# A change to a kernel

A Trainium2 kernel in raw Bass. Each change is traced through the code before it is run; then its result is given, and at the end why.

## The inputs

From the reference program:

~~~python
kernel_name = 'mk_flamingo_gated_d2_seqx_r4_aa1a4b'
~~~

The reference program's inputs, by name, type and shape:

~~~text
x: float32 [8, 112, 256]
ctx_1024: float32 [8, 375, 256]
mask_Bx1xSxS2_ik1: int32 [8, 1, 112, 375]
mask_BxSxS2_bk1: bool [8, 112, 375]
g_xattn: float32 [2]
g_ffn: float32 [2]
L0_xattn_Wq: float32 [256, 256]
L0_xattn_bq: float32 [256]
L0_xattn_Wk: float32 [256, 256]
L0_xattn_bk: float32 [256]
L0_xattn_Wv: float32 [256, 256]
L0_xattn_bv: float32 [256]
L0_xattn_Wo: float32 [256, 256]
L0_ffn_Ws1: float32 [256, 1024]
L0_ffn_bs1: float32 [1024]
L0_ffn_Ws2: float32 [512, 256]
L0_ffn_bs2: float32 [256]
L0_ffn_We1: float32 [12, 256, 1536]
L0_ffn_be1: float32 [12, 1536]
L0_ffn_We2: float32 [12, 768, 256]
L0_ffn_be2: float32 [12, 256]
L0_ffn_Wr: float32 [256, 12]
L0_ffn_br: float32 [12]
L1_xattn_Wq: float32 [256, 256]
L1_xattn_Wk: float32 [256, 256]
L1_xattn_Wv: float32 [256, 256]
L1_xattn_Wo: float32 [256, 256]
L1_ffn_Wp: float32 [256, 256]
L1_ffn_bp: float32 [256]
L1_ffn_We: float32 [8, 256, 256]
L1_ffn_be: float32 [8, 256]
L1_ffn_Vg: float32 [8, 256, 64]
~~~

## The kernel

This version passes the check below. Parts that the changes do not touch are left out, as marked.

~~~python
from contextlib import ExitStack
import concourse.bass as bass
from concourse import mybir
F32 = mybir.dt.float32
F32R = mybir.dt.float32r
BF16 = mybir.dt.bfloat16
I32 = mybir.dt.int32
U32 = mybir.dt.uint32
U8 = mybir.dt.uint8
ALU = mybir.AluOpType
ACT = mybir.ActivationFunctionType
AX = mybir.AxisListType
B = 8
S = 112
# ... lines 15 to 20 stand in the diff
DH = D // H
G = 4
SCALE = float(DH) ** -0.5
EPS = 1e-5
NEG1 = -1e30
FAR = 3e38
NQ = 4
HQ = H // NQ
# ... lines 29 to 34 left out
SLOT = 128
# ... lines 36 to 42 left out
EP = E1 // 2
# ... lines 44 to 53 left out
def constants():
# ... lines 55 to 58 left out
    for h in range(HQ):
        for a in range(2):
            c[64 * a + h * DH:64 * a + (h + 1) * DH, C_HEADQ + h] = 1
    for g in range(G):
        for j in range(4):
            row = C_SPREAD + (g // 2) * 128 + 32 * j + (g % 2) * DH
            c[4 * g + j, row:row + DH] = 1
# ... lines 66 to 70 left out
def above(eng, sem, value):
    if not isinstance(value, int) or value > 0:
        eng.wait_ge(sem, value)
def hold(eng, sem, value, passed):
    if not isinstance(value, int) or value > 0:
        eng.wait_ge(sem, value)
        eng.sem_inc(passed, 1)
def pairs(eng, body, n=B // 2):
# ... lines 79 to 94 left out
class Memory:
# ... lines 96 to 98 left out
    def open_phase(self, nc):
        self.spent, self.live = self.live, (ExitStack(), [])
        stack, handles = self.live
        def sem(name):
            handles.append(stack.enter_context(nc.semaphore(name)))
            return handles[-1]
# ... lines 105 to 112 left out
def build(nc, d, phases=6):
    with ExitStack() as ctx:
        def sb(name, shape, dt=F32, stack=ctx):
            return stack.enter_context(nc.sbuf_tensor(name, shape, dt))
# ... lines 117 to 125 left out
        m.gates = sb("gates", [128, 4])
# ... lines 127 to 131 left out
        m.ctxT = sb("ctxT", [128, 2, KD, KEYS])
        m.xe_last = sb("xe_last", [128, 4 * S])
        m.bank = [ctx.enter_context(nc.psum_tensor(f"bank{i}", [128, 512], F32)) for i in range(8)]
        m.passed = ctx.enter_context(nc.semaphore("passed"))
        m.ctx_in = [ctx.enter_context(nc.semaphore(f"ctx{u}_in")) for u in range(2)]
        m.kv_done, m.kv_copied = ctx.enter_context(nc.semaphore("kv_done")), ctx.enter_context(nc.semaphore("kv_copied"))
        m.kh_done, m.kl_done, m.v_zero = (ctx.enter_context(nc.semaphore(n)) for n in ("ctx_kh_done", "ctx_kl_done", "ctx_v_zero"))
# ... lines 139 to 150 stand in the diff
                m.pos = sb("pos", [S, 2, B], U32, kv)
                m.first_tile = sb("first_tile", [1, E0 + 2], I32, kv)
                m.first_tiles = sb("first_tiles", [1, E0 // 2], I32, kv)
                m.xg_d = nc.dram_tensor("xg", [((1 << TB) + 2) * SLOT, D], F32, kind="Internal").ap()
                m.keys_d = nc.dram_tensor("keys", [B, 2, D, KEYS], F32, kind="Internal").ap()
                m.queries_d = nc.dram_tensor("queries", [2, D, B * S], F32, kind="Internal").ap()
# ... lines 157 to 166 left out
        else:
            with nc.semaphore("x_out") as x_out, nc.Block() as block:
# ... lines 169 to 174 left out
def load_expert_first(eng, d, m, e, u):
    w1_in = m.expert_in[0]
    src = d["L0_ffn_We1"][e:e + 1] if isinstance(e, int) else d["L0_ffn_We1"][bass.ds(e, 1)]
    eng.dma_start(m.w1[:, u, :, :], src.rearrange("a (k p) n -> p (a k) n", p=128)).then_inc(w1_in[u], 16)
def load_expert_rest(eng, d, m, e, u):
# ... lines 180 to 182 left out
    eng.dma_start(m.b1[:, u, :], of(d["be1T"]).rearrange("a p n -> (a p) n")).then_inc(b1_in[u], 16)
    eng.dma_start(m.w2[:, u, :, :], of(d["L0_ffn_We2"]).rearrange("a (k p) n -> p (a k) n", p=128)).then_inc(w2_in[u], 16)
    eng.dma_start(m.b2[:, u, :], of(d["L0_ffn_be2"]).rearrange("a n -> (a n)").partition_broadcast(128)).then_inc(b2_in[u], 16)
def load_context(sp, d, m, b, u):
    hold(sp, m.kv_done, 4 * (b - 1), m.passed)
    src = d["ctxT"][b:b + 1] if isinstance(b, int) else d["ctxT"][bass.ds(b, 1)]
    sp.dma_start(m.ctxT[:, u, :, :], src.rearrange("a (k p) n -> p (a k) n", p=128)).then_inc(m.ctx_in[u], 16)
def project_context(pe, m, b, banks):
    u = b % 2
    pe.wait_ge(m.ctx_in[u], 8 * (b - u) + 16)
    for part in range(4):
        bank = banks[part]
        if part < 2:
            above(pe, m.kv_copied, 2 * (b - 1) + part + 1)
            for t in ((0, 1) if part == 0 else (2,)):
                for k in range(KD):
                    mm = pe.matmul(bank[:KW, (t % 2) * D:(t % 2 + 1) * D], m.ctxT[:, u, k, t * KW:(t + 1) * KW],
                                   m.wv1[:, k, :], start=k == 0, stop=k == KD - 1)
        else:
            above(pe, m.kl_done, 2 * (b - 1) + part - 1)
            for k in range(KD):
                mm = pe.matmul(bank[:, 0:KEYS], m.wk1[:, k, (part - 2) * 128:(part - 1) * 128], m.ctxT[:, u, k, :],
                               start=k == 0, stop=k == KD - 1)
        mm.then_inc(m.kv_done, 1)
def copy_context(act, m, b, banks):
    u = b % 2
    if b == 0:
        act.wait_ge(m.v_zero, 1)
    for part in range(2):
        ts = slice(0, 2) if part == 0 else slice(2, 3)
        n = (ts.stop - ts.start) * D
        act.wait_ge(m.kv_done, 4 * b + part + 1)
        dst = m.v[:, b, ts.start * H // 2:ts.stop * H // 2, 0::2, :]
        act.activation(dst, banks[part][:KW, 0:n].rearrange("p (i a r) -> p i a r", a=2, r=DH), ACT.Copy).then_inc(m.kv_copied, 1)
    above(act, m.keys_out[u], 8 * (b - u))
    for k in range(KD):
        act.wait_ge(m.kv_done, 4 * b + 3 + k)
        act.activation(m.khl[:, u, 0, k, :], banks[2 + k][:, 0:KEYS], ACT.Copy).then_inc(m.kh_done, 1)
def low_context(dve, m, b, banks):
    u = b % 2
    for k in range(KD):
        dve.wait_ge(m.kh_done, KD * b + k + 1)
        dve.tensor_tensor(m.khl[:, u, 1, k, :], banks[2 + k][:, 0:KEYS], m.khl[:, u, 0, k, :].bitcast(F32),
                          ALU.subtract).then_inc(m.kl_done, 1)
def store_keys(sp, m, b):
    u = b % 2
    sp.wait_ge(m.kl_done, KD * (b + 1))
    sp.dma_start(m.keys_d[b].rearrange("a (k p) n -> p (a k) n", p=128),
                 m.khl[:, u, :, :, :].rearrange("p a k n -> p (a k) n").bitcast(F32)).then_inc(m.keys_out[u], 16)
def normalise_rows(dve, m, row_stat, row_mv, row_dev, row_rstd, rows_done, x_loaded=None):
# ... lines 233 to 242 left out
    for t in range(B):
        dve.tensor_scalar(m.xn[:, t, :], m.x[:, t, :], m.mv[:, t, 0:1], m.rstd[:, t:t + 1],
                          ALU.subtract, ALU.mult).then_inc(rows_done, 1)
# ... lines 246 to 255 left out
def copy_turned(act, m, banks, turned, turned_copied):
    for t in range(B):
        act.wait_ge(turned, t + 1)
        act.activation(m.xT[:, :, t * S:(t + 1) * S], banks[t % 2][:, 0:KD * S].rearrange("p (k n) -> p k n", k=KD),
                       ACT.Copy).then_inc(turned_copied, 1)
def silu_attention_phase(nc, d, m):
    sem = m.open_phase(nc)
    with ExitStack() as ctx:
        def sb(name, shape, dt=F32):
            return ctx.enter_context(nc.sbuf_tensor(name, shape, dt))
# ... lines 266 to 270 left out
        ks = sb("ks0", [128, 2, NQ, KEYS], F32R)
# ... lines 272 to 274 left out
        qd = sb("qd0", [128, 2, 2, NQ, HQ, S], F32R)
# ... lines 276 to 287 left out
        row_stat, row_mv, row_dev, row_rstd, rows_done, turned, turned_copied = (sem(n) for n in
# ... lines 289 to 291 left out
        ks_in = [sem("ks_in0"), sem("ks_in1")]
# ... lines 293 to 298 left out
        with nc.Block() as block:
            @block.sync
            def _(sp):
# ... lines 302 to 309 left out
                def stack_low(b, u):
                    hold(sp, kl_done, KD * (b + 1), m.passed)
                    sp.dma_start(ks[64:128, u, 0::2, :].bitcast(F32), kl[0:64, u, :, :].bitcast(F32)).then_inc(ks_in[u], 16)
                    sp.dma_start(ks[0:64, u, 1::2, :].bitcast(F32), kl[64:128, u, :, :].bitcast(F32)).then_inc(ks_in[u], 16)
# ... lines 314 to 320 left out
                for u in range(2):
                    sp.wait_ge(ks_in[u], 32 * (B // 2))
# ... lines 323 to 325 left out
            def _(pool):
                pool.memset(v[:], 0.0).then_inc(v_zero, 1)
                pool.dma_start(wo[:], d["L0_xattn_WoT"].rearrange("(k p) n -> p k n", p=128)).then_inc(wo_in, 16)
                def spread_low(b, u):
                    for g in range(NQ):
                        above(pool, score_done, C * (b - 1))
                        q = q2[:, 1, g, b * S:(b + 1) * S] if isinstance(b, int) else q2[:, 1, g, bass.ds(b * S, S)]
                        pool.tensor_tensor(qd[:, u, 1, g, :, :], spread_over(q, 1, HQ),
                                           spread_over(m.const[:, C_HEADQ:C_HEADQ + HQ], 2, S), ALU.mult).then_inc(qdl_done, 1)
# ... lines 335 to 349 left out
            def _(act):
# ... lines 351 to 362 left out
                def high_keys(b, u):
                    for k in range(KD):
                        act.wait_ge(k_done, KD * b + k + 1)
                        for a in range(2):
                            rows = slice(64 * a, 64 * a + 64)
# ... lines 368 to 378 left out
                act.activation(m.gates[:], m.graw[:], ACT.Tanh).then_inc(gates_done, 1)
# ... lines 380 to 398 left out
            def _(dve):
# ... lines 400 to 411 left out
                def mask_chunks(b, u, g):
                    for t in range(KT):
                        slot = attn[:, (g * KT + t) % AR, :, :]
                        dve.wait_ge(silu_done, C * b + g * KT + t + 1)
                        dve.tensor_tensor(slot, slot, spread_over(keep[:, u, t, :], 1, 4), ALU.mult).then_inc(attn_done, 1)
                def low_keys(b, u):
                    for k in range(KD):
                        dve.wait_ge(kh_done, KD * b + k + 1)
                        for a in range(2):
                            rows = slice(64 * a, 64 * a + 64)
# ... lines 422 to 427 left out
                for n in range(2 * NQ):
# ... lines 429 to 432 left out
                    dve.scalar_tensor_tensor(out=q2[:, 1, n % NQ, half], in0=m.bank[n % 3][:, 0:4 * S], scalar=bq[:, n % NQ:n % NQ + 1],
                                             in1=q2[:, 0, n % NQ, half].bitcast(F32), op0=ALU.add, op1=ALU.subtract).then_inc(ql_copied, 1)
                turn_mask(0, 0)
                dve.wait_ge(gates_done, 1)
                def residual(b):
                    dve.wait_ge(proj_done, b + 1)
                    xb = at(m.x, b).rearrange("p a n -> p (a n)")
                    dve.scalar_tensor_tensor(out=xb, in0=m.bank[7][:S, 0:D], scalar=m.gates[:S, 0:1], in1=xb,
                                             op0=ALU.mult, op1=ALU.add).then_inc(x_done, 1)
# ... lines 442 to 460 left out
            def _(pe):
# ... lines 462 to 483 left out
                pe.wait_ge(turned_copied, B)
# ... lines 485 to 496 left out
                def scores(b, u, g):
                    if g == 0:
                        pe.wait_ge(ks_in[u], 16 * (b - u) + 32)
# ... lines 500 to 546 left out
def route_phase(nc, d, m):
    sem = m.open_phase(nc)
    wr, br, ws1, bs1, ws2, bs2, ys, wts, pos, xg_d = m.wr, m.br, m.ws1, m.bs1, m.ws2, m.bs2, m.ys, m.wts, m.pos, m.xg_d
    with ExitStack() as ctx:
        def sb(name, shape, dt=F32):
            return ctx.enter_context(nc.sbuf_tensor(name, shape, dt))
# ... lines 553 to 563 left out
        run = sb("run", [128, B + 1, E0])
        three = sb("three", [1, E0 // 2])
        over, tiles = sb("over", [128, E0, THR]), sb("tiles", [128, E0])
# ... lines 567 to 569 left out
        row_stat, row_mv, row_dev, row_rstd, rows_done, turned, turned_copied = (sem("r" + n) for n in
            ("row_stat", "row_mv", "row_dev", "row_rstd", "rows_done", "turned", "turned_copied"))
# ... lines 572 to 576 left out
        with nc.Block() as block:
            @block.sync
            def _(sp):
# ... lines 580 to 586 left out
                for b in range(2):
                    store_keys(sp, m, b)
                sp.wait_ge(scattered, 16 * 2 * B)
                load_slots(sp, m, 0)
            @block.gpsimd
# ... lines 592 to 597 stand in the diff
                for t in range(B):
                    for c in range(2):
                        pool.indirect_dma_start(out=xg_d, out_offset=bass.IndirectOffsetOnAxis(ap=pos[:, c, t:t + 1], axis=0),
# ... lines 601 to 603 left out
            def _(act):
                deviations(act, m, row_mv, row_dev)
                copy_context(act, m, 0, m.bank[2:6])
                copy_turned(act, m, m.bank[0:2], turned, turned_copied)
                copy_context(act, m, 1, m.bank[2:6])
# ... lines 609 to 617 left out
            def _(dve):
# ... lines 619 to 627 left out
                low_context(dve, m, 0, m.bank[2:6])
                dve.wait_ge(logit_done, 1)
                then(dve.tensor_tensor(logit[:], m.bank[7][:S, 0:B * E0].rearrange("p (t e) -> p t e", t=B),
                                       spread_over(br[:], 1, B), ALU.add))
                then(dve.tensor_scalar(logit[:], logit[:], 1.0 / TAU, None, ALU.mult))
# ... lines 633 to 643 left out
                dve.tensor_tensor(both[:], hot[:, 0, :, :], hot[:, 1, :, :], ALU.add).then_inc(both_done, 1)
                low_context(dve, m, 1, m.bank[2:6])
                dve.wait_ge(ex_done, 1)
                then(dve.tensor_scalar(den[:], ex[:], 1.0, None, ALU.add))
                then(dve.reciprocal(wts[:, 0, :], den[:]))
                then(dve.tensor_tensor(wts[:, 1, :], ex[:], wts[:, 0, :], ALU.mult))
# ... lines 650 to 673 left out
                for n in range(2 * SM):
                    dve.wait_ge(gelu_done, n + 1)
                    dve.scalar_tensor_tensor(out=act_s[:, n % SM, (n // SM) * 4 * S:(n // SM + 1) * 4 * S],
                                             in0=m.bank[2 + 2 * (n % 2)][:, 0:4 * S], scalar=bs1[:, n % SM:n % SM + 1],
                                             in1=gel[:, n % 2, :], op0=ALU.add, op1=ALU.mult).then_inc(act_done, 1)
                for t in range(B):
                    dve.wait_ge(y_done, t + 1)
                    dve.tensor_tensor(ys[:, t, :], m.bank[t % 2][:S, 0:D], bs2[:], ALU.add).then_inc(y_copied, 1)
            @block.tensor
            def _(pe):
                project_context(pe, m, 0, m.bank[2:6])
                transpose_rows(pe, m, m.bank[0:2], rows_done, turned, turned_copied)
                pe.wait_ge(turned_copied, B)
# ... lines 687 to 719 left out
def load_slots(eng, m, j):
    rows = m.xg_d[j * SLOT:(j + 1) * SLOT, :] if isinstance(j, int) else m.xg_d[bass.ds(j * SLOT, SLOT), :]
    eng.dma_start(m.xg[:], rows).then_inc(m.rows_in, 16)
def turn_slots(pe, m, j):
    pe.wait_ge(m.rows_in, 16 * j + 16)
    above(pe, m.turned_copied, j)
# ... lines 726 to 728 left out
def copy_turned_slots(act, m, j):
    act.wait_ge(m.turned, j + 1)
    act.activation(m.xgT[:], m.bank[3][:, 0:KD * SLOT].rearrange("p (k n) -> p k n", k=KD), ACT.Copy).then_inc(m.turned_copied, 1)
    load_slots(act, m, j + 1)
def expert_phase(nc, d, m):
    sem = m.open_phase(nc)
    with ExitStack() as ctx:
        def sb(name, shape, dt=F32):
            return ctx.enter_context(nc.sbuf_tensor(name, shape, dt))
        C = HM // 2
        gel, act_e = sb("gel_e", [128, C, 2, SLOT]), sb("act_e", [128, HM, SLOT])
        y, none = sb("y_rows", [128, D]), sb("no_rows", [128, D])
# ... lines 741 to 745 left out
        def experts(eng, expert, tile, after=None):
            def pair(i, more):
                three = eng.value_load(m.first_tiles[0:1, bass.ds(i, 1)], min_val=0, max_val=(1 << 3 * TB) - 1)
                bounds = [three & (1 << TB) - 1, (three >> TB) & (1 << TB) - 1, three >> 2 * TB]
                for u in range(2):
                    expert(i, u)
                    with eng.Fori(bounds[u], bounds[u + 1]) as j:
# ... lines 753 to 755 left out
            with eng.Fori(0, E0 // 2 - 1) as i:
                pair(i, True)
            pair(E0 // 2 - 1, False)
        with nc.Block() as block:
            @block.sync
            def _(sp):
                sp.sem_inc(y_out, 16)
                load_context(sp, d, m, 2, 0)
                load_context(sp, d, m, 3, 1)
# ... lines 765 to 767 left out
                experts(sp, lambda i, u: None, store, lambda i, u: load_expert_rest(sp, d, m, 2 * i + u + 2, u))
            @block.gpsimd
            def _(pool):
# ... lines 771 to 779 stand in the diff
            def _(act):
                def gelus(j, u):
                    for c in range(C):
                        act.wait_ge(h_done, C * j + c + 1)
                        act.wait_ge(act_done, C * j + c + 1)
# ... lines 785 to 794 left out
            def _(dve):
                dve.sem_inc(act_done, C)
                dve.sem_inc(y_copied, 1)
                def multiply(j, u):
                    for c in range(C):
                        dve.wait_ge(gelu_done, C * j + c + 1)
                        dve.wait_ge(y_done, j + 1)
                        for i in range(2):
                            ins = dve.scalar_tensor_tensor(out=act_e[:, 2 * c + i, :], in0=m.bank[c][:, i * SLOT:(i + 1) * SLOT],
                                                           scalar=m.b1[:, u, 2 * c + i:2 * c + i + 1], in1=gel[:, c, i, :],
                                                           op0=ALU.add, op1=ALU.mult)
# ... lines 806 to 808 left out
                    dve.tensor_tensor(y[:], m.bank[4][:, 0:D], m.b2[:, u, :], ALU.add).then_inc(y_copied, 1)
# ... lines 810 to 814 left out
            def _(pe):
                pe.sem_inc(y_done, 1)
                def tile(j, u):
                    pe.wait_ge(m.turned_copied, j + 1)
# ... lines 819 to 837 left out
    m.close_phase()
def soft_attention_phase(nc, d, m):
    sem = m.open_phase(nc)
# ... lines 841 to 849 stand in the diff
        oT = sb("oT1", [128, 2, KD, S])
        maskr = sb("maskr1", [S, 2, KEYS], U8)
        bias = sb("bias1", [S, 2, KEYS])
        PR = 5
        sm = m.xn[:].rearrange("p t n -> p (t n)")[:, 0:PR * KEYS].rearrange("p (r n) -> p r n", r=PR)
        p = m.ys[:].rearrange("p t n -> p (t n)")[:, 0:PR * KEYS].rearrange("p (r n) -> p r n", r=PR)
        TR = 8
        pT = sb("pT", [KW, TR, KT, S])
        least = sb("least", [S, PR])
# ... lines 859 to 869 stand in the diff
            ("bias_done", "score_done", "max_done", "exp_done"))
        pT_done, pT_copied, pTa_copied, pv_done = sem("pT_done1"), sem("pT_copied1"), sem("pTa_copied1"), sem("pv_done1")
        rinv_done, rT_done, rT_copied, rb_done, norm_done = (sem(n + "1") for n in
# ... lines 873 to 882 left out
        first = [flat[1][:, q * 4 * S:(q + 1) * 4 * S] for q in range(EP)]
        second = [flat[0][:, KD * E1 * R1:KD * E1 * R1 + 4 * S], m.xe_last[:]] + [
            ap[:].rearrange("p k n -> p (k n)")[:, 0:4 * S] for ap in (m.wk1, m.wv1)]
        m.xe = [first, second]
        m.vd = [f[:, i * 2 * D:(i + 1) * 2 * D].rearrange("p (a n) -> p a n", a=2) for f in flat[2:] for i in range(2)]
        vg_in, vd_zero, vd_in, xe_done, xe_copied = (sem(n) for n in ("vg_in", "vd_zero", "vd_in", "xe_done", "xe_copied"))
        stat2, mv2, dev2, rstd2, rows2, turned2, turned2_copied = (sem("g" + n) for n in
            ("row_stat", "row_mv", "row_dev", "row_rstd", "rows_done", "turned", "turned_copied"))
        HB = B // 2
        AH = sorted((h - TL) % H for h in (0, 2, 4, 6, 8, 9, 10, 12, 14))
        def wait_probs_copied(eng, b, h):
            if h < 0:
                b, h = b - 1, h + H
            if isinstance(b, int) and b < 0:
                return
            if h in AH:
# ... lines 899 to 904 stand in the diff
                def read_keys(b):
                    u = b % 2
                    sp.wait_ge(m.keys_out[u], 8 * (b - u) + 16)
                    for c in range(4):
                        sp.dma_start(ks[32 * c:32 * c + 32, u, :, 0:KEYS].bitcast(F32),
                                     m.keys_d[b, c % 2].rearrange("(i r) n -> r i n", r=32)).then_inc(ks_in[u], 16)
# ... lines 911 to 913 left out
                    sp.dma_start(maskr[:, u, :], d["mask1"][b]).then_inc(mask_in[u], 16)
                def store_queries(half):
                    sp.wait_ge(ql_copied, KD * (half + 1))
# ... lines 917 to 949 stand in the diff
                sp.wait_ge(vd_zero, EP)
                for e in range(E1):
                    a = e % 2
# ... lines 953 to 955 left out
            def _(pool):
                end = pool.value_load(m.first_tile[0:1, E0:E0 + 1], min_val=1, max_val=ET)
                hold(pool, m.y_out, 16 * end + 16, m.passed)
                for t in range(B):
                    for c in range(2):
# ... lines 961 to 967 stand in the diff
                    pool.wait_ge(mask_in[u], 8 * (b - u) + 16)
                    above(pool, max_done, H * (b - 1))
                    pool.tensor_scalar(bias[:, u, :], maskr[:, u, :], 0.0, NEG1, ALU.is_gt, ALU.mult).then_inc(bias_done, 1)
                for t in range(B):
# ... lines 972 to 977 stand in the diff
                for b in range(2, B):
                    turn_mask(b)
            @block.scalar
            def _(act):
                def half_rows_deviations(half):
                    act.wait_ge(row_mv, HB * (half + 1))
                    ts = slice(HB * half, HB * (half + 1))
                    act.activation(m.dev[:, ts], m.mv[:, ts, 1], ACT.Sqrt, bias=m.const[:S, C_EPS:C_EPS + 1]).then_inc(row_dev, 1)
                def half_turned(half):
                    for t in range(HB * half, HB * (half + 1)):
                        act.wait_ge(turned, t + 1)
                        act.activation(m.xT[:, :, t * S:(t + 1) * S], m.bank[t % 2][:, 0:KD * S].rearrange("p (k n) -> p k n", k=KD),
                                       ACT.Copy).then_inc(turned_copied, 1)
                def high_queries(half):
# ... lines 992 to 1009 stand in the diff
                def copy_probs(b, h):
                    n = H * b + h
                    act.wait_ge(pT_done, n + 1)
# ... lines 1013 to 1015 left out
                def batch(b, u):
                    for h in range(H):
                        n = H * b + h
                        if (h - TL) % H in AH and (h >= TL or not known(b, 0)):
                            copy_probs(b if h >= TL else b - 1, (h - TL) % H)
# ... lines 1021 to 1028 left out
                for h in range(TL):
                    if (h - TL) % H in AH:
                        copy_probs(B - 1, H - TL + h)
                turn_sums(B - 1, 1)
                def half_deviations(half):
                    act.wait_ge(mv2, HB * (half + 1))
                    ts = slice(HB * half, HB * (half + 1))
                    act.activation(m.dev[:, ts], m.mv[:, ts, 1], ACT.Sqrt, bias=m.const[:S, C_EPS:C_EPS + 1]).then_inc(dev2, 1)
                half_deviations(0)
                for half in range(2):
                    for t in range(HB * half, HB * (half + 1)):
# ... lines 1040 to 1045 left out
                        act.activation(m.xe[half][q], m.bank[2 + n % 2][:, 0:4 * S], ACT.Copy).then_inc(xe_copied, 1)
                        if n == 0:
                            half_deviations(1)
            @block.vector
# ... lines 1050 to 1064 stand in the diff
                def normalise_half(half):
                    dve.wait_ge(row_dev, half + 1)
                    ts = slice(HB * half, HB * (half + 1))
                    dve.reciprocal(m.rstd[:, ts], m.dev[:, ts]).then_inc(row_rstd, 1)
                    dve.wait_ge(row_rstd, half + 1)
                    for t in range(HB * half, HB * (half + 1)):
                        dve.tensor_scalar(m.xn[:, t, :], m.x[:, t, :], m.mv[:, t, 0:1], m.rstd[:, t:t + 1],
                                          ALU.subtract, ALU.mult).then_inc(rows_done, 1)
                def low_queries(half):
                    for k in range(KD):
                        dve.wait_ge(qh_copied, KD * half + k + 1)
# ... lines 1076 to 1099 stand in the diff
                    dve.wait_ge(score_done, n + 1)
                    dve.tensor_tensor_reduce(sm[:, n % PR, :], m.bank[n % 3][:S, 0:KEYS], bias[:, u, :], -SCALE, FAR,
                                             ALU.add, ALU.min, least[:, n % PR:n % PR + 1]).then_inc(max_done, 1)
                def copy_probs(b, h):
                    n = H * b + h
# ... lines 1105 to 1107 left out
                def invert_sums(b, u):
                    dve.wait_ge(exp_done, H * (b + 1))
# ... lines 1110 to 1113 left out
                def divide(b, u):
                    dve.wait_ge(rb_done, b + 1)
                    dve.wait_ge(o_copied, b + 1)
                    dve.tensor_tensor(oT[:, u, :, :], m.bank[7][:, 0:KD * S].rearrange("p (c n) -> p c n", c=KD), oT[:, u, :, :],
                                      ALU.mult).then_inc(norm_done, 1)
                def residual(b, u):
                    dve.wait_ge(proj_done, b + 1)
                    xb = at(m.x, b).rearrange("p a n -> p (a n)")
                    dve.scalar_tensor_tensor(out=xb, in0=m.bank[7][:S, 0:D], scalar=m.gates[:S, 1:2], in1=xb,
                                             op0=ALU.mult, op1=ALU.add).then_inc(x_done, 1)
                def batch(b, u):
                    dve.wait_ge(bias_done, b + 1)
                    for h in range(H):
                        n = H * b + h
                        maximum(b, u, h)
                        if (h - TL) % H not in AH and (h >= TL or not known(b, 0)):
                            copy_probs(b if h >= TL else b - 1, (h - TL) % H)
# ... lines 1131 to 1141 left out
                for h in range(TL):
                    if (h - TL) % H not in AH:
                        copy_probs(B - 1, H - TL + h)
                invert_sums(B - 1, 1)
                copy_out(B - 1, 1)
                def half_stats(half):
                    dve.wait_ge(x_done, B if half else HB)
                    for t in range(HB * half, HB * (half + 1)):
                        dve.bn_stats(m.stat[:, t, :], m.x[:, t, :]).then_inc(stat2, 1)
                    for t in range(HB * half, HB * (half + 1)):
                        dve.wait_ge(stat2, t + 1)
                        dve.bn_aggr(m.mv[:, t, :], m.stat[:, t, :]).then_inc(mv2, 1)
                def half_rows(half):
                    dve.wait_ge(dev2, half + 1)
                    ts = slice(HB * half, HB * (half + 1))
                    dve.reciprocal(m.rstd[:, ts], m.dev[:, ts]).then_inc(rstd2, 1)
                    dve.wait_ge(rstd2, half + 1)
                    for t in range(HB * half, HB * (half + 1)):
                        dve.tensor_scalar(m.xn[:, t, :], m.x[:, t, :], m.mv[:, t, 0:1], m.rstd[:, t:t + 1],
                                          ALU.subtract, ALU.mult).then_inc(rows2, 1)
# ... lines 1162 to 1168 left out
            def _(pe):
                def turn_rows(half):
                    for t in range(HB * half, HB * (half + 1)):
                        pe.wait_ge(rows_done, t + 1)
                        above(pe, turned_copied, t - 1)
# ... lines 1174 to 1176 left out
                def project_queries(half):
                    pe.wait_ge(turned_copied, HB * (half + 1))
                    above(pe, ql_copied, KD * half)
                    for c in range(KD):
                        for k in range(KD):
# ... lines 1182 to 1205 stand in the diff
                    n = H * b + h
                    pe.wait_ge(exp_done, n + 1)
                    wait_probs_copied(pe, b, h - 3)
# ... lines 1209 to 1211 left out
                def values(b, u, g):
# ... lines 1213 to 1218 left out
                    for t in range(KT):
                        for j in range(4):
                            h = 4 * g + j
                            mm = pe.matmul(ovbank[32 * j:32 * j + 2 * DH, (g // 2) * S:(g // 2 + 1) * S],
                                           m.v[:, b, t * H // 2 + 4 * (g // 2) + j, g % 2:g % 2 + 2, :], pT[:, h % TR, t, :],
                                           start=g % 2 == 0 and t == 0, stop=g % 2 == 1 and t == KT - 1, tile_position=(0, 32 * j))
                    mm.then_inc(pv_done, 1)
                def turn_sums(b, u):
                    pe.wait_ge(rinv_done, b + 1)
                    above(pe, x_done, b)
                    pe.transpose(m.bank[7][:H, 0:S], rinv[:, u, :], m.ident[:S, :S]).then_inc(rT_done, 1)
                def spread_sums(b, u):
                    pe.wait_ge(rT_copied, b + 1)
                    for c in range(KD):
                        mm = pe.matmul(m.bank[7][:, c * S:(c + 1) * S], m.const[:H, C_SPREAD + c * 128:C_SPREAD + (c + 1) * 128],
# ... lines 1234 to 1241 left out
                def batch(b, u):
                    first = known(b, 0)
                    for h in range(H):
                        scores(b, u, h)
                        if h >= TL or not first:
                            turn_probs(b if h >= TL else b - 1, (h - TL) % H)
                        if h in (1, 5) and not first:
# ... lines 1249 to 1251 left out
                        if not first:
# ... lines 1253 to 1269 left out
                for half in range(2):
# ... lines 1271 to 1276 left out
                    pe.wait_ge(turned2_copied, HB * (half + 1))
# ... lines 1278 to 1287 left out
def gated_phase(nc, d, m):
    sem = m.open_phase(nc)
    with ExitStack() as ctx:
        def sb(name, shape, dt=F32):
            return ctx.enter_context(nc.sbuf_tensor(name, shape, dt))
# ... lines 1293 to 1305 left out
        over, overb, onesb = sb("over1", [S, B, E1]), sb("overb", [S, B, E1], BF16), sb("ones1", [S, S], BF16)
# ... lines 1307 to 1325 left out
        with nc.Block() as block:
# ... lines 1327 to 1367 left out
            def _(dve):
# ... lines 1369 to 1431 left out
                dve.tensor_tensor(w9[:, :, 0:E1], fw[:], spread_over(rinv[:], 2, E1), ALU.mult).then_inc(w_done, 1)
                dve.wait_ge(w_done, 1)
                n = 0
                for t in range(B):
# ... lines 1436 to 1445 left out
                    dve.scalar_tensor_tensor(out=m.x[:, t, :], in0=acc[:, t % 2, :], scalar=m.gates[:S, 3:4], in1=m.x[:, t, :],
                                             op0=ALU.mult, op1=ALU.add).then_inc(tile_done, 1)
# ... lines 1448 to 1528 left out
~~~

## The check

Each version is built for the chip and then run in the instruction-level simulator with its race detector on. The run must end, and the outputs must be finite and agree with the reference within bounds. A version can fail by a data race, a semaphore race, a deadlock, NaN or inf, wrong values, a read of memory that it has not written, or a refusal by the build. The simulator fills memory that was never written with NaN and refuses most reads of bytes that still belong to an earlier tile.

## Change 1, to the kernel above

~~~diff
--- before.py
+++ after.py
@@ -15,6 +15,7 @@
 D = 256
 KD = D // 128
 KEYS = 375
+EVEN = KEYS + KEYS % 2
 KT = 3
 KW = KEYS // KT
 H = 16
@@ -139,12 +140,15 @@
         m.keys_out = [ctx.enter_context(nc.semaphore(f"keys{u}_out")) for u in range(2)]
         m.rows_in, m.turned, m.turned_copied = (ctx.enter_context(nc.semaphore(n)) for n in ("slots_in", "slots_turned", "slots_copied"))
         m.later_in = ctx.enter_context(nc.semaphore("later_in"))
+        m.pad_zero, m.ks_first, m.qd_first = (ctx.enter_context(nc.semaphore(n)) for n in ("ks_pad_zero", "ks_first", "qd1_first"))
+        m.shared_added = ctx.enter_context(nc.semaphore("shared_added"))
         m.expert_in = [[ctx.enter_context(nc.semaphore(f"{n}{u}_in")) for u in range(2)] for n in ("w1_", "b1_", "w2_", "b2_")]
         m.ident = m.const[:, C_ID:C_ID + 128]
         silu_attention_phase(nc, d, m)
         if phases > 1:
             with ExitStack() as kv:
                 m.khl = sb("khl", [128, 2, 2, KD, KEYS], F32R, kv)
+                m.ks = sb("ks1", [128, 2, H // 2, EVEN], F32R, kv)
                 m.v = sb("v", [KW, B, KT * H // 2, 3, DH], F32, kv)
                 m.ys = sb("ys", [S, B, D], F32, kv)
                 m.wts = sb("wts", [S, 2, B], F32, kv)
@@ -592,6 +596,7 @@
             def _(pool):
                 m.clear_spent(pool)
                 pool.memset(m.v[:, :, :, 1, :], 0.0).then_inc(m.v_zero, 1)
+                pool.memset(m.ks[:, :, :, KEYS:EVEN].bitcast(F32), 0.0).then_inc(m.pad_zero, 1)
                 pool.memset(zeros[:], 0.0).then_inc(zero_done, 1)
                 pool.wait_ge(zero_out, 16 * (XROWS // ZR))
                 pool.wait_ge(pos_done, 1)
@@ -771,9 +776,22 @@
                 m.clear_spent(pool)
                 pool.memset(none[:], 0.0).then_inc(none_done, 1)
                 pool.wait_ge(none_done, 1)
+                for t in range(B):
+                    pool.tensor_scalar(m.ys[:, t, :], m.ys[:, t, :], m.gates[:S, 2:3], None, ALU.mult).then_inc(m.shared_added, 1)
+                pool.tensor_scalar(m.wts[:], m.wts[:], m.gates[:S, 2:3], None, ALU.mult).then_inc(m.shared_added, 1)
+                for t in range(B):
+                    pool.wait_ge(m.shared_added, t + 1)
+                    pool.tensor_tensor(m.x[:, t, :], m.ys[:, t, :], m.x[:, t, :], ALU.add).then_inc(m.shared_added, 1)
                 end = pool.value_load(m.first_tile[0:1, E0:E0 + 1], min_val=1, max_val=ET)
                 with pool.Fori(end, ET + 1) as j:
                     pool.dma_start(m.y_d[bass.ds(j * SLOT, SLOT), :], none[:]).then_inc(none_out, 16)
+                for b in range(2):
+                    pool.wait_ge(m.keys_out[b], 16)
+                    for c in range(4):
+                        pool.wait_ge(m.turned_copied, 4 * b + c + 2)
+                        pool.dma_start(m.ks[32 * c:32 * c + 32, b, :, 0:KEYS].bitcast(F32),
+                                       m.keys_d[b, c % 2].rearrange("(i r) n -> r i n", r=32)).then_inc(m.ks_first, 16)
+                pool.wait_ge(m.ks_first, 128)
                 spare = pool.value_load(m.first_tile[0:1, E0 + 1:E0 + 2], min_val=1, max_val=ET + 1)
                 pool.wait_ge(none_out, 16 * spare)
             @block.scalar
@@ -841,9 +859,7 @@
     with ExitStack() as ctx:
         def sb(name, shape, dt=F32):
             return ctx.enter_context(nc.sbuf_tensor(name, shape, dt))
-        EVEN = KEYS + KEYS % 2
-        PAIRS = H // 2
-        ks = sb("ks1", [128, 2, PAIRS, EVEN], F32R)
+        ks = m.ks
         qs = sb("qs1", [128, 2, KD, B * S], F32R)
         qd = sb("qd1", [128, 2, H, S], F32R)
         yg = sb("yg", [S, 2, B, D])
@@ -859,11 +875,11 @@
         rsum, rinv = sb("hsum", [S, 2, H]), sb("hinv", [S, 2, H])
         rT = m.xe_last[:H, 0:2 * S].rearrange("p (u n) -> p u n", u=2)
         got = [sem(f"got{t}") for t in range(B)]
-        added, ready = sem("added"), sem("x_ready")
+        added = sem("added")
         row_stat, row_mv, row_dev, row_rstd, rows_done, turned, turned_copied = (sem(n + "1") for n in
             ("row_stat", "row_mv", "row_dev", "row_rstd", "rows_done", "turned", "turned_copied"))
         q_done, qh_copied, ql_copied, queries_out = (sem(n + "1") for n in ("q_done", "qh_copied", "ql_copied", "queries_out"))
-        pad_zero, qd_zero = sem("pad_zero1"), sem("qd_zero1")
+        qd_zero = sem("qd_zero1")
         ks_in, qd_in = [sem("ks1_in0"), sem("ks1_in1")], [sem("qd1_in0"), sem("qd1_in1")]
         mask_in = [sem("mask1_in0"), sem("mask1_in1")]
         bias_done, score_done, max_done, exp_done = (sem(n + "1") for n in
@@ -899,6 +915,14 @@
                 eng.wait_ge(pTa_copied, len(AH) * b + AH.index(h) + 1)
             else:
                 eng.wait_ge(pT_copied, (H - len(AH)) * b + len([i for i in range(h + 1) if i not in AH]))
+        def read_queries(eng, b, parts, landed):
+            u = b % 2
+            eng.wait_ge(queries_out, 16 * (b // HB + 1))
+            for c in parts:
+                rows = m.queries_d[c // 2, :, b * S:(b + 1) * S].rearrange("(i a r) n -> a r i n", a=2, r=DH)
+                for a in range(2):
+                    first = 32 * c + DH * a
+                    eng.dma_start(qd[first:first + DH, u, a::2, :].bitcast(F32), rows[a]).then_inc(landed, 16)
         with nc.Block() as block:
             @block.sync
             def _(sp):
@@ -917,33 +941,25 @@
                     cols = slice(half * 4 * S, (half + 1) * 4 * S)
                     sp.dma_start(m.queries_d.rearrange("a (k p) n -> p (a k) n", p=128)[:, :, cols],
                                  qs[:].rearrange("p a k n -> p (a k) n")[:, :, cols].bitcast(F32)).then_inc(queries_out, 16)
-                def read_queries(b):
-                    u = b % 2
-                    sp.wait_ge(queries_out, 16 * (b // 4 + 1))
-                    for c in range(4):
-                        rows = m.queries_d[c // 2, :, b * S:(b + 1) * S].rearrange("(i a r) n -> a r i n", a=2, r=DH)
-                        for a in range(2):
-                            first = 32 * c + DH * a
-                            sp.dma_start(qd[first:first + DH, u, a::2, :].bitcast(F32), rows[a]).then_inc(qd_in[u], 16)
+                load_context(sp, d, m, 4, 0)
+                store_keys(sp, m, 2)
+                sp.wait_ge(got[0], 32)
                 for b in range(2):
-                    read_keys(b)
                     read_mask(b)
-                for b in range(2, 5):
-                    load_context(sp, d, m, b + 2, b % 2)
-                    store_keys(sp, m, b)
+                for b in range(5, B):
+                    load_context(sp, d, m, b, b % 2)
+                    store_keys(sp, m, b - 2)
                 store_queries(0)
                 sp.wait_ge(qd_zero, 1)
-                for b in range(2):
-                    read_queries(b)
-                load_context(sp, d, m, 7, 1)
-                store_keys(sp, m, 5)
+                read_queries(sp, 0, (0, 1), qd_in[0])
+                read_queries(sp, 1, range(4), qd_in[1])
                 store_keys(sp, m, 6)
+                store_keys(sp, m, 7)
                 store_queries(1)
-                store_keys(sp, m, 7)
                 for b in range(2, B):
                     sp.wait_ge(score_done, H * (b - 1))
                     read_keys(b)
-                    read_queries(b)
+                    read_queries(sp, b, range(4), qd_in[b % 2])
                     read_mask(b)
                 sp.wait_ge(m.kv_done, 4 * B)
                 sp.dma_start(m.vg, d["VgT"].rearrange("(k p) n -> p k n", p=128)).then_inc(vg_in, 16)
@@ -961,7 +977,6 @@
                         pool.indirect_dma_start(out=yg[:, c, t, :], out_offset=None, in_=m.y_d[0:(ET + 1) * SLOT, :],
                                                 in_offset=bass.IndirectOffsetOnAxis(ap=m.pos[:, c, t:t + 1], axis=0)).then_inc(got[t], 16)
                 pool.memset(qd[:].bitcast(F32), 0.0).then_inc(qd_zero, 1)
-                pool.memset(ks[:, :, :, KEYS:EVEN].bitcast(F32), 0.0).then_inc(pad_zero, 1)
                 m.clear_spent(pool)
                 def turn_mask(b):
                     u = b % 2
@@ -972,6 +987,8 @@
                     pool.wait_ge(got[t], 32)
                 for b in range(2):
                     turn_mask(b)
+                pool.wait_ge(qd_zero, 1)
+                read_queries(pool, 0, (2, 3), m.qd_first)
                 pool.wait_ge(ql_copied, 2 * KD)
                 for q in range(EP):
                     pool.memset(m.vd[q], 0.0).then_inc(vd_zero, 1)
@@ -992,18 +1009,17 @@
                     for k in range(KD):
                         act.wait_ge(q_done, KD * half + k + 1)
                         act.activation(qs[:, 0, k, half * 4 * S:(half + 1) * 4 * S], qbank[k][:, 0:4 * S], ACT.Copy).then_inc(qh_copied, 1)
-                copy_context(act, m, 2, m.bank[2:6])
-                copy_context(act, m, 3, m.bank[2:6])
+                for b in range(2, 5):
+                    copy_context(act, m, b, m.bank[2:6])
                 half_rows_deviations(0)
-                copy_context(act, m, 4, m.bank[2:6])
+                copy_context(act, m, 5, m.bank[2:6])
                 half_turned(0)
                 high_queries(0)
+                copy_context(act, m, 6, m.bank[2:6])
                 half_rows_deviations(1)
-                copy_context(act, m, 5, m.bank[2:6])
-                copy_context(act, m, 6, m.bank[2:6])
+                copy_context(act, m, 7, m.bank[2:6])
                 half_turned(1)
                 high_queries(1)
-                copy_context(act, m, 7, m.bank[2:6])
                 def turn_sums(b, u):
                     act.wait_ge(rT_done, b + 1)
                     act.activation(rT[:, u, :], m.bank[7][:H, 0:S], ACT.Copy).then_inc(rT_copied, 1)
@@ -1050,15 +1066,10 @@
             def _(dve):
                 def add_rows(t):
                     dve.wait_ge(got[t], 32)
-                    dve.scalar_tensor_tensor(out=m.ys[:, t, :], in0=yg[:, 0, t, :], scalar=m.wts[:, 0, t:t + 1], in1=m.ys[:, t, :],
-                                             op0=ALU.mult, op1=ALU.add).then_inc(added, 1)
-                    dve.wait_ge(added, 2 * t + 1)
-                    dve.scalar_tensor_tensor(out=m.ys[:, t, :], in0=yg[:, 1, t, :], scalar=m.wts[:, 1, t:t + 1], in1=m.ys[:, t, :],
-                                             op0=ALU.mult, op1=ALU.add).then_inc(added, 1)
-                    dve.wait_ge(added, 2 * t + 2)
-                    dve.scalar_tensor_tensor(out=m.x[:, t, :], in0=m.ys[:, t, :], scalar=m.gates[:S, 2:3], in1=m.x[:, t, :],
-                                             op0=ALU.mult, op1=ALU.add).then_inc(ready, 1)
-                    dve.wait_ge(ready, t + 1)
+                    for c in range(2):
+                        dve.scalar_tensor_tensor(out=m.x[:, t, :], in0=yg[:, c, t, :], scalar=m.wts[:, c, t:t + 1], in1=m.x[:, t, :],
+                                                 op0=ALU.mult, op1=ALU.add).then_inc(added, 1)
+                        dve.wait_ge(added, 2 * t + c + 1)
                     dve.bn_stats(m.stat[:, t, :], m.x[:, t, :]).then_inc(row_stat, 1)
                     dve.wait_ge(row_stat, t + 1)
                     dve.bn_aggr(m.mv[:, t, :], m.stat[:, t, :]).then_inc(row_mv, 1)
@@ -1076,24 +1087,24 @@
                         cols = slice(half * 4 * S, (half + 1) * 4 * S)
                         dve.tensor_tensor(qs[:, 1, k, cols], qbank[k][:, 0:4 * S], qs[:, 0, k, cols].bitcast(F32),
                                           ALU.subtract).then_inc(ql_copied, 1)
+                low_context(dve, m, 2, m.bank[2:6])
                 add_rows(0)
-                low_context(dve, m, 2, m.bank[2:6])
                 add_rows(1)
+                low_context(dve, m, 3, m.bank[2:6])
                 add_rows(2)
-                low_context(dve, m, 3, m.bank[2:6])
                 add_rows(3)
+                low_context(dve, m, 4, m.bank[2:6])
                 normalise_half(0)
-                low_context(dve, m, 4, m.bank[2:6])
                 add_rows(4)
+                low_context(dve, m, 5, m.bank[2:6])
                 add_rows(5)
                 low_queries(0)
                 add_rows(6)
                 add_rows(7)
-                low_context(dve, m, 5, m.bank[2:6])
+                low_context(dve, m, 6, m.bank[2:6])
                 normalise_half(1)
-                low_context(dve, m, 6, m.bank[2:6])
+                low_context(dve, m, 7, m.bank[2:6])
                 low_queries(1)
-                low_context(dve, m, 7, m.bank[2:6])
                 def maximum(b, u, h):
                     n = H * b + h
                     above(dve, exp_done, n - PR + 1)
@@ -1182,24 +1193,28 @@
                             mm = pe.matmul(qbank[c][:, 0:4 * S], m.wq1[:, k, c * 128:(c + 1) * 128],
                                            m.xT[:, k, half * 4 * S:(half + 1) * 4 * S], start=k == 0, stop=k == KD - 1)
                         mm.then_inc(q_done, 1)
-                for b in (2, 3, 4):
+                for b in range(2, 6):
                     project_context(pe, m, b, m.bank[2:6])
                 turn_rows(0)
                 project_queries(0)
-                for b in (5, 6):
+                for b in (6, 7):
                     project_context(pe, m, b, m.bank[2:6])
                 turn_rows(1)
                 project_queries(1)
-                project_context(pe, m, 7, m.bank[2:6])
                 pe.wait_ge(ql_copied, 2 * KD)
                 pe.wait_ge(m.kv_copied, 2 * B)
                 pe.wait_ge(m.kl_done, KD * B)
-                pe.wait_ge(pad_zero, 1)
+                pe.wait_ge(m.pad_zero, 1)
                 def scores(b, u, h):
                     n = H * b + h
                     if h == 0:
-                        pe.wait_ge(ks_in[u], 32 * (b - u) + 64)
-                        pe.wait_ge(qd_in[u], 64 * (b - u) + 128)
+                        if b < 2:
+                            pe.wait_ge(m.ks_first, 64 * b + 64)
+                        else:
+                            pe.wait_ge(ks_in[u], 32 * (b - u))
+                        if b == 0:
+                            pe.wait_ge(m.qd_first, 64)
+                        pe.wait_ge(qd_in[u], 64 * b + 64)
                     above(pe, max_done, n - 2)
                     pe.matmul(m.bank[n % 3][:S, 0:EVEN], qd[:, u, h, :], ks[:, u, h // 2, :], start=True, stop=True).then_inc(score_done, 1)
                 def turn_probs(b, h):
~~~

### Trace

1. The hunks, in the diff's order.
 - `EVEN` becomes a module constant, 375 + 1 = 376.
 - New persistent semaphores are `pad_zero`, `ks_first`, `qd_first` and `shared_added`. `m.ks` [128, 2, 8, 376] F32R moves into the `kv` stack.
 - Route phase: Pool zeroes column 375 of `m.ks`.
 - Expert phase: Pool scales `ys` and `wts` by gate 2, adds `ys` to `x`, and loads `m.ks` for batches 0 and 1.
 - Soft phase declarations: `ks = m.ks`; `ready` and the local `pad_zero` go.
 - `read_queries` takes an engine, parts and a semaphore.
 - SP order changes. Pool loses the pad memset and gains half of batch 0's queries.
 - ACT, DVE and PE orders change. `add_rows` is shortened. The score waits on keys and queries change.

2. Pad and allocation. `m.ks` costs 2·8·376·4 = 24064 bytes per partition, now live in route and expert too. The soft phase drops the same amount. The route and expert totals cannot be formed, since many of their tensors are left out. The pad memset covers [128, 2, 8, 1] in SBUF, legal on Pool. The DMAs write 0:375 only, so they never overlap it. PE still has `pe.wait_ge(m.pad_zero, 1)`, and that semaphore is outside the phase lists that `clear_spent` handles.

3. Pool arithmetic in the expert phase. All operands are F32 in SBUF, with `m.gates[:S, 2:3]` as a [112, 1] scalar. The eight `ys` scalings raise `shared_added` to 8 and `wts` raises it to 9. The add for t = 0 waits for 1, t = 3 for 4, and t = 7 for 8. Each count names the scaling of that same row, because one engine increments in its queue order. The Trainium skill (GPSIMD Engine Reference) warns that consecutive Pool instructions are no barrier between cores. Here the dependent pair has a completion wait, and the rows keep their partitions.

4. Is the sum the same? Before: x + g·(ys + w0·y0 + w1·y1). After: x + g·ys, then + (g·w0)·y0 and + (g·w1)·y1. `added` runs 2t+1, 2t+2, and `bn_stats` follows the second wait. The values agree up to rounding.

5. Who else touches `ys`, `wts` and `x` meanwhile? The printed expert code reads none of them. Route's last write of `ys[:, 7, :]` is on DVE, with Pool's read in the next Block. DVE reads `x` and the scaled `wts` one Block after Pool writes them. Both rest on the end of a Block, whose own lines are not printed. `p` aliases `m.ys` in the soft phase, and `add_rows` no longer reads `ys`, so there is one hazard fewer.

6. Early key loads. `store_keys` for 0 and 1 put 16 on `keys_out[0]` and on `keys_out[1]`; Pool waits for 16 on each. No third store is issued before the soft phase in the printed lines. Destination [32, 8, 375] matches the source `(i r) n -> r i n` with 256 rows and r = 32.
 The throttle waits are `4 * b + c + 2`: 2, 3, 4, 5, then 6, 7, 8, 9. Can `turned_copied` fail to reach 9? There are 8·112·2 = 1792 scattered rows, and at 128 per slot at least 14 tiles. `copy_turned_slots` adds one per tile. The tile chain printed waits on nothing Pool does later. This closes.

7. `ks_first` is shared by eight DMAs, and the skill's DMA page warns that a partial count does not tell which one landed. Pool waits for 128, the full 8·16, inside the expert block. PE's later 64 and 128 come after that block, so no partial count can satisfy them wrongly.

8. Counts for the scores. `ks_in[0]` gets its first 64 from batch 2: wait 32·2 = 64; batch 3 waits 32·2 = 64 on `ks_in[1]`; batch 7 waits 192 after three loads. `qd_in[0]` has 64 after batch 0, 192 after batch 2 and 320 after batch 4; the wait 64b+64 gives 64, 192, 320. `qd_in[1]` has 128, 256, 384, 512 for b = 1, 3, 5, 7; the waits match. `qd_first` gets two parts times two DMAs, 64, as PE asks.

9. Can Pool's `queries_out >= 16` be met by a mix of the two stores? SP issues `store_queries(0)`, then its own `read_queries(sp, 0, (0, 1), ...)` waits for 16, and only later comes `store_queries(1)`. The first 16 are therefore complete before the second store begins. Pool's read uses columns 0:112, the second store 448:896.
 Pool waits `qd_zero` before writing `qd`. SP's refill for b = 2 waits `score_done >= 16`, which lies behind PE's `qd_first` wait. The same wait protects `m.ks`.

10. New order, batches 2 to 5. SP's load of 4 needs `kv_done` 12, from projecting 2, whose context was loaded in the expert phase. `store_keys(2)` needs `kl_done` 6, now first on DVE. SP then waits `got[0]`, fed by Pool DMAs issued before any mask wait.
 Load 5 needs 16 (project 3, which needs `kl_done` 6). Store 3 needs `kl_done` 8, after `add_rows(1)`. Load 6 needs 20; project 4 has `ctx_in[0]` 48 from load 4. ACT copy 4 needs `keys_out[0]` 32, store 2. Load 7 needs 24; project 5 has `ctx_in[1]` 48. ACT copy 5 needs `keys_out[1]` 32, store 3. DVE's low 5 follows `normalise_half(0)`, whose deviation ACT computes before copy 5. No circle here.

11. Batches 6 and 7. `store_queries(0)` needs `low_queries(0)`: PE turns and projects after project 5, ACT turns after copy 5, DVE reaches it after `add_rows(5)`. PE project 6 needs `kl_done` 12 and `ctx_in[0]` 64, both available. ACT copy 6 needs `keys_out[0]` 48, store 4. DVE low 6 precedes `normalise_half(1)`; ACT gives that deviation right after copy 6. Project 7 needs `kl_done` 14, from low 6. Copy 7 needs `keys_out[1]` 48, store 5. PE's `turn_rows(1)` follows project 7, and ACT turns after copy 7. SP's stores 6 and 7 need 14 and 16, then `store_queries(1)` needs `ql_copied` 4. All advance.
 Pool's wait on `queries_out` sits after masks 0 and 1, which SP loads before any query work.

12. PSUM and key buffers under the new order. Each context bank is guarded by `kv_copied` or `kl_done` of the previous batch. Each `khl` half is rewritten only after `keys_out` of two batches earlier. Store 6 needs `kl_done` 14, behind copy 6's wait for 48, so completions on `keys_out[0]` do not mix. Before scores PE waits `ql_copied` 4, `kv_copied` 16 and `kl_done` 16, covering the reused banks. The definition of `qbank` is left out.

13. Names: `HB`, `qd` and `queries_out` are bound before `read_queries` is called, and its `first` is local. No printed line still uses `ready`, `PAIRS` or the old `pad_zero`.

14. Weighing: no printed fault was met. The riskiest new access is the Pool load into `m.ks` consumed a phase later by PE, closed by `pool.wait_ge(m.ks_first, 128)`. What remains open is SBUF space in the route and expert phases with 24064 more bytes, and the unprinted Block end. The forecast is that the version passes.

Verdict before the run: it passes the check (chance of passing: 82 in 100).

### Result

The version passed the check. It also gave the right result on a Trainium2 chip.

## Why change 1 passed

A near version failed with a data race:

~~~text
RaceCondition: Single-core race (core 0)
WRITE(maskr1) without proper synchronization with prior op READ(y_rows) that updates ey_out to 352, but this WRITE only waited on ey_out >= 336. Both are SDMA packets (numbered per (queue, engine) ring, over the whole run, in the order their producers registered them): prior is packets on HWDGE queue of SP (qSPDynamicHW) engines 0,1,2,3,4,5,6,7,8,9,10,11,12,13,14,15 (#105 on engine 0); current is packets on HWDGE queue of SP (qSPDynamicHW) engines 0,1,2,3,4,5,6,7,8,9,10,11,12,13,14,15 (#107 on engine 0): the two DMAs spray these bytes over their engines differently (or the simulator does not k [cut]
[cut]
~~~

From that version to this one (the hunks that bear on the fault; 2 others are left out):

~~~diff
--- before.py
+++ after.py
@@ -943,7 +943,8 @@
                                  qs[:].rearrange("p a k n -> p (a k) n")[:, :, cols].bitcast(F32)).then_inc(queries_out, 16)
                 load_context(sp, d, m, 4, 0)
+                store_keys(sp, m, 2)
+                sp.wait_ge(got[0], 32)
                 for b in range(2):
                     read_mask(b)
-                store_keys(sp, m, 2)
                 for b in range(5, B):
                     load_context(sp, d, m, b, b % 2)
~~~

The easiest place to break is SP's early mask load, which refills SBUF that the expert phase used. The near version's message names WRITE(`maskr1`) against READ(`y_rows`): the write was known to follow `ey_out` 336, while the last row store brings it to 352. So one 16-count store of `y_rows` could still be reading. There `read_mask(b)` came right after `load_context(sp, d, m, 4, 0)`, and that pair orders nothing against that store.

Here `sp.wait_ge(got[0], 32)` stands before `read_mask`. `got[0]` is raised by Pool's gathers, issued only after `hold(pool, m.y_out, 16 * end + 16, m.passed)`. The full 32 on `got[0]` therefore follows the last store's completion. The rule comes from the DMA skill page: one queue is no substitute for the wait, and the full completion count shows that the earlier DMA has finished; here, as the message puts it, the two DMAs spray the bytes over their engines differently, so the queue does not order them. The message shows the checker enforcing it for these two DMAs, which by its words spray these bytes over their engines differently (or the simulator cannot tell).

The kernel before the change also issued masks early, after `read_keys(b)`. It was likely protected by layout: moving `ks1` into the `kv` stack shifts `y_rows` by 24064 bytes but not `maskr1`. Addresses are not printed, so this is not run.

The trace in hindsight. The forecast was right. The counts in steps 6, 8, 10 and 11 recompute. The decisive place was only touched: step 10 read `got[0]` for a deadlock and never asked why SP waits there, or which expert tensor `maskr1` covers. Step 14 ranked the `m.ks` load riskiest instead. The pass settles the open SBUF space in the route and expert phases and the Block end for this build. Steps 5 and 6 rested on left-out lines, for the Block end and the tile chain; step 12 left `qbank` open.

To carry over. When a change moves a tensor to a longer-lived stack or issues a phase's first DMA write earlier, find which DMA of the previous phase may still read those bytes, and where the two DMAs are on different queues or spray the bytes over their engines differently, as here, order them, for example by a wait on its full completion count, direct or through a chain such as `got[0]`.
